# A change to a kernel

A Trainium2 kernel in Tile for eight cores. Each change is traced through the code before it is run; then its result is given, and at the end why.

## The reference

~~~python
import numpy as np
import jax
import jax.numpy as jnp
def _softmax(x, axis=-1):
    return jax.nn.softmax(x, axis=axis)
def _gelu(x):
    return jax.nn.gelu(x, approximate=True)
def _silu(x):
    return jax.nn.silu(x)
def _sigmoid(x):
    return jax.nn.sigmoid(x)
def _layernorm(x, axis=-1, eps=1e-05):
    m = jnp.mean(x, axis=axis, keepdims=True)
    v = jnp.var(x, axis=axis, keepdims=True)
    return (x - m) / jnp.sqrt(v + eps)
def _scatter_add(tgt, idx, src, axis=0):
    return tgt.at[idx].add(src)
def _segment_sum(src, seg, n):
    return jax.ops.segment_sum(src, seg, n)
kernel_name = 'mk_adj_resnorm_d2_adj_r2_6a0649'
def setup_float32(seed: int=0):
    np.random.seed(seed)
    _w = jnp.asarray
    def _rec_inputs():
        import jax
        import jax.numpy as jnp
        _gk = jax.random.key(0)
        x = -0.0002928 + 1 * jax.random.normal(jax.random.fold_in(_gk, 1), (2048, 256), jnp.float32)
        _a = jax.random.bernoulli(jax.random.fold_in(_gk, 2), 0.000976562, (2048, 2048))
        _a = jnp.logical_or(_a, jnp.swapaxes(_a, -1, -2))
        _a = jnp.logical_or(_a, jnp.eye(2048, dtype=bool))
        _af = _a.astype(jnp.float32)
        _af = _af * jax.random.uniform(jax.random.fold_in(_gk, 3), (2048, 2048), jnp.float32, 0.05, 5.41998)
        adj = _af
        return (x, adj)
    x, adj = _rec_inputs()
    def _L0_gnn_setup():
        import jax, jax.numpy as jnp
        import numpy as np
        N = 4096
        D = 256
        EPS = 1e-12
        key = jax.random.key(0)
        k1, k2 = jax.random.split(key)
        cur = jax.random.normal(k1, (N, D), dtype=jnp.float32)
        incidence_m = jax.random.normal(k2, (N, N), dtype=jnp.float32)
        return {'cur': cur, 'incidence_m': incidence_m}
    _L0_gnn_all = _L0_gnn_setup()
    _L0_gnn_in = {k: v for k, v in _L0_gnn_all.items() if k in ()}
    del _L0_gnn_all
    def _L1_gnn_setup():
        import jax, jax.numpy as jnp
        import numpy as np
        N = 3072
        D_IN = 256
        D_OUT = 256
        DENSITY = 0.005
        key = jax.random.key(0)
        ks = jax.random.split(key, 12)
        x = jax.random.normal(ks[0], (N, D_IN), dtype=jnp.float32)
        adj_a = (jax.random.uniform(ks[1], (N, N)) < DENSITY).astype(jnp.float32)
        adj_b = (jax.random.uniform(ks[2], (N, N)) < DENSITY).astype(jnp.float32)
        W_sa = jax.random.normal(ks[3], (D_IN, D_OUT), dtype=jnp.float32) * (1.414 / np.sqrt(D_IN + D_OUT))
        a_sa = jax.random.normal(ks[4], (1, 2 * D_OUT), dtype=jnp.float32) * (1.414 / np.sqrt(1 + 2 * D_OUT))
        stdv = 1.0 / np.sqrt(D_OUT)
        W_gcnb = jax.random.uniform(ks[5], (D_IN, D_OUT), minval=-stdv, maxval=stdv, dtype=jnp.float32)
        b_gcnb = jax.random.uniform(ks[6], (D_OUT,), minval=-stdv, maxval=stdv, dtype=jnp.float32)
        s = 1.0 / np.sqrt(2 * D_IN)
        Wa = jax.random.uniform(ks[7], (1, 2 * D_IN), minval=-s, maxval=s, dtype=jnp.float32)
        ba = jax.random.uniform(ks[8], (1,), minval=-s, maxval=s, dtype=jnp.float32)
        Wb = jax.random.uniform(ks[9], (1, 2 * D_IN), minval=-s, maxval=s, dtype=jnp.float32)
        bb = jax.random.uniform(ks[10], (1,), minval=-s, maxval=s, dtype=jnp.float32)
        return {'x': x, 'adj_a': adj_a, 'adj_b': adj_b, 'W_sa': W_sa, 'a_sa': a_sa, 'W_gcnb': W_gcnb, 'b_gcnb': b_gcnb, 'Wa': Wa, 'ba': ba, 'Wb': Wb, 'bb': bb}
    _L1_gnn_all = _L1_gnn_setup()
    _L1_gnn_in = {k: v for k, v in _L1_gnn_all.items() if k in ('W_sa', 'a_sa', 'W_gcnb', 'b_gcnb', 'Wa', 'ba', 'Wb', 'bb')}
    del _L1_gnn_all
    return {'x': x, 'adj': adj, 'L1_gnn_W_sa': _L1_gnn_in['W_sa'], 'L1_gnn_a_sa': _L1_gnn_in['a_sa'], 'L1_gnn_W_gcnb': _L1_gnn_in['W_gcnb'], 'L1_gnn_b_gcnb': _L1_gnn_in['b_gcnb'], 'L1_gnn_Wa': _L1_gnn_in['Wa'], 'L1_gnn_ba': _L1_gnn_in['ba'], 'L1_gnn_Wb': _L1_gnn_in['Wb'], 'L1_gnn_bb': _L1_gnn_in['bb']}
def reference_float32(x, adj, L1_gnn_W_sa, L1_gnn_a_sa, L1_gnn_W_gcnb, L1_gnn_b_gcnb, L1_gnn_Wa, L1_gnn_ba, L1_gnn_Wb, L1_gnn_bb):
    import jax
    import jax.numpy as jnp
    def _L0_gnn_ref(cur, incidence_m):
        import jax, jax.numpy as jnp
        import numpy as np
        N = 4096
        D = 256
        EPS = 1e-12
        mask = incidence_m > 0
        head = jax.lax.stop_gradient(mask.astype(incidence_m.dtype))
        head = head / jnp.maximum(jnp.sqrt(jnp.sum(head * head, axis=-1, keepdims=True)), EPS)
        inc = incidence_m + head
        edge_fea = inc @ cur
        edge_degree = jnp.sum(inc, axis=-1, keepdims=True)
        return edge_fea / edge_degree
    def _L1_gnn_ref(x, adj_a, adj_b, W_sa, a_sa, W_gcnb, b_gcnb, Wa, ba, Wb, bb):
        import jax, jax.numpy as jnp
        import numpy as np
        N = 3072
        D_IN = 256
        D_OUT = 256
        DENSITY = 0.005
        type_sum_a = adj_a @ x
        type_sum_b = adj_b @ x
        attn_a = jax.nn.sigmoid(jnp.concatenate([type_sum_a, x], axis=1) @ Wa.T + ba)
        attn_b = jax.nn.sigmoid(jnp.concatenate([type_sum_b, x], axis=1) @ Wb.T + bb)
        h = x @ W_sa
        Hd = h.shape[1]
        s_left = h @ a_sa[0, :Hd]
        s_right = h @ a_sa[0, Hd:]
        scores = s_left[:, None] + s_right[None, :]
        e = jnp.where(adj_a != 0, jnp.exp(-jax.nn.leaky_relu(scores, 0.01)), 0.0)
        attn = e / (jnp.sum(e, axis=1, keepdims=True) + 1e-05)
        x_a = attn @ h
        x_b = adj_b @ (x @ W_gcnb) + b_gcnb
        return jax.nn.sigmoid(attn_a * x_a + attn_b * x_b)
    x = _layernorm(x + _L0_gnn_ref(x, adj), axis=-1)
    x = _layernorm(x + _L1_gnn_ref(x, adj, adj, L1_gnn_W_sa, L1_gnn_a_sa, L1_gnn_W_gcnb, L1_gnn_b_gcnb, L1_gnn_Wa, L1_gnn_ba, L1_gnn_Wb, L1_gnn_bb), axis=-1)
    return x
_drawn_inputs = setup_float32
def setup_float32(seed=0):
    import zlib
    import numpy as np
    out = dict(_drawn_inputs(seed))
    spreads = {}
    factors = {'L1_gnn_a_sa': 2.986, 'L1_gnn_b_gcnb': 8.0}
    for name, (base, spread) in spreads.items():
        noise = np.random.default_rng([zlib.crc32(name.encode()), seed]).standard_normal(out[name].shape)
        drawn = base * np.exp(spread * noise) if base else spread * noise
        out[name] = jnp.asarray(drawn.astype(out[name].dtype))
    for name, factor in factors.items():
        out[name] = (out[name] * factor).astype(out[name].dtype)
    return out
def setup_inputs():
    return {k: jnp.asarray(v).astype(jnp.bfloat16) for k, v in setup_float32(0).items()}
def reference(**inputs):
    out = reference_float32(**{k: v.astype(jnp.float32) for k, v in inputs.items()})
    return jax.tree.map(lambda v: v.astype(jnp.bfloat16), out)
~~~

## The kernel

This version passes the check below.

~~~python
import math
from concourse import bass, mybir
from concourse.libnrt import PhysicalAddress, get_dma_mask_from_physical, logical_to_physical_core_id
F32 = mybir.dt.float32
BF16 = mybir.dt.bfloat16
ALU = mybir.AluOpType
ACT = mybir.ActivationFunctionType
ENG = mybir.EngineType
PSUM = bass.MemoryType.PSUM
GROUPS = [list(range(8))]
D = 256
PIECES = ((0, 0, 64), (0, 64, 128), (1, 0, 64), (1, 64, 128))
def input_shard_spec():
    return {"adj": (("core_a", "core_b", "hbm"), None)}
def kernel(tc, ins, outs):
    nc = tc.nc
    x, adj = ins["x"], ins["adj"]
    W_sa, a_sa = ins["L1_gnn_W_sa"], ins["L1_gnn_a_sa"]
    W_g, b_g = ins["L1_gnn_W_gcnb"], ins["L1_gnn_b_gcnb"]
    Wa, ba, Wb, bb = ins["L1_gnn_Wa"], ins["L1_gnn_ba"], ins["L1_gnn_Wb"], ins["L1_gnn_bb"]
    out = outs[0]
    V, S, G, T = nc.vector, nc.scalar, nc.gpsimd, nc.tensor
    AX = mybir.AxisListType.X
    with tc.tile_pool(name="c", bufs=1) as cp, tc.tile_pool(name="w", bufs=2) as wp, tc.tile_pool(
        name="ps", bufs=1, space=PSUM
    ) as pp, tc.manual_schedule(engines={ENG.PE, ENG.DVE, ENG.Activation, ENG.SP, ENG.Pool}):
        a0c = [cp.tile([128, 512], BF16, name=f"a0c{c}") for c in range(4)]
        a1h = [cp.tile([128, 1024], BF16, name=f"a1h{c}") for c in range(2)]
        a_nat = [[a[:] for a in a0c], [a1h[c // 2][:, (c % 2) * 512 : (c % 2 + 1) * 512] for c in range(4)]]
        m_nat = [[cp.tile([128, 512], BF16, name=f"m_nat{t}{c}") for c in range(4)] for t in range(2)]
        x_sb = [cp.tile([128, 4, 257], BF16, name=f"x_sb{c}") for c in range(4)]
        x_loc = cp.tile([128, 2, D], BF16, name="x_loc")
        wsa = cp.tile([128, 2, D], BF16, name="wsa")
        wsaT = cp.tile([128, 2, D], BF16, name="wsaT")
        wg = cp.tile([128, 2, 258], BF16, name="wg")
        wr2 = cp.tile([128, 2, 2], BF16, name="wr2")
        bg_row = cp.tile([1, 258], BF16, name="bg_row")
        a_row = cp.tile([1, 512], BF16, name="a_row")
        a_rep = cp.tile([128, 4, 128], BF16, name="a_rep")
        ones_m = cp.tile([128, 128], BF16, name="ones_m")
        ident = cp.tile([128, 128], BF16, name="ident")
        eps = cp.tile([128, 2], F32, name="eps")
        NH = cp.tile([128, 1], F32, name="NH")
        warm = cp.tile([128, 512], BF16, name="warm")
        dummy = cp.tile([128, 1], F32, name="dummy")
        at = cp.tile([128, 16, 256], BF16, name="at")
        nt = cp.tile([128, 16, 256], BF16, name="nt")
        edge = cp.tile([128, 16, 256], BF16, name="edge")
        eraw = cp.tile([128, 16, 256], BF16, name="eraw")
        sl_sb = cp.tile([128, 256], F32, name="sl_sb")
        et = cp.tile([128, 16, 256], BF16, name="et")
        x1p = [cp.tile([128, 258], BF16, name=f"x1p{t}") for t in range(2)]
        x1a = [cp.tile([128, 8, 130], BF16, name=f"x1a{t}") for t in range(2)]
        x1b = [cp.tile([128, 8, 128], BF16, name=f"x1b{t}") for t in range(2)]
        x1t = cp.tile([128, 2, 256], BF16, name="x1t")
        sr = [cp.tile([128, 8, 1], F32, name=f"sr{t}") for t in range(2)]
        msr = [cp.tile([128, 3, 8], F32, name=f"msr{t}") for t in range(2)]
        kmul = cp.tile([128, 3, 8], F32, name="kmul")
        th = cp.tile([128, 2, 2], F32, name="th")
        sg = cp.tile([128, 2, 2], F32, name="sg")
        isg = cp.tile([128, 2], F32, name="isg")
        den = cp.tile([128, 2], F32, name="den")
        ca = cp.tile([128, 2], F32, name="ca")
        wl_rep = cp.tile([128, 2, 128], BF16, name="wl_rep")
        pe = cp.tile([128, 2], F32, name="pe")
        uA = cp.tile([128, 2, 256], BF16, name="uA")
        e001 = cp.tile([128, 1], F32, name="e001")
        srl = cp.tile([128, 2], F32, name="srl")
        dj = cp.tile([128, 2], F32, name="dj")
        hp = [cp.tile([128, 258], BF16, name=f"hp{t}") for t in range(2)]
        hg = [cp.tile([128, 8, 258], BF16, name=f"hg{t}") for t in range(2)]
        o_loc = [cp.tile([128, D], BF16, name=f"o_loc{t}") for t in range(2)]
        og = [cp.tile([128, 8, D], BF16, name=f"og{t}") for t in range(2)]
        V.memset(warm[:], 0.0)
        for c in range(4):
            V.memset(x_sb[c][:, :, 256:257], 1.0)
        V.memset(eps[:], 1e-5)
        V.memset(NH[:], -0.5)
        for i, v in enumerate((-1.0, 1.0, -0.99)):
            V.memset(kmul[:, i, :], v)
        for t in range(2):
            V.memset(hp[t][:, 256:258], 1.0)
        V.memset(e001[:], math.exp(-0.01))
        V.memset(og[1][:], 0.0)
        xv = x.rearrange("(c q p) d -> c p q d", p=128, q=4)
        def load_a0(eng, c):
            eng.dma_start(a_nat[0][c], adj[0:128, c * 512 : (c + 1) * 512])
        def load_a1(eng, c):
            eng.dma_start(a1h[c][:], adj[128:256, c * 1024 : (c + 1) * 1024])
        def load_x(eng, c):
            eng.dma_start(x_sb[c][:, :, 0:256], xv[c])
        load_a0(nc.sync, 0)
        load_a0(S, 2)
        load_a0(nc.sync, 1)
        load_a0(S, 3)
        S.activation(dummy[:], eps[:, 0:1], ACT.Sqrt)
        load_a1(nc.sync, 0)
        load_a1(nc.sync, 1)
        load_x(nc.sync, 0)
        load_x(nc.sync, 1)
        nc.sync.dma_start(wsa[:], W_sa.rearrange("(k p) d -> p k d", p=128))
        load_x(nc.sync, 2)
        load_x(nc.sync, 3)
        pid = nc.sync.partition_id()
        nc.sync.dma_start(x_loc[:], x[bass.ds(pid * 256, 256), :].rearrange("(t p) d -> p t d", t=2))
        G.dma_start(a_row[:], a_sa[:, :])
        G.memset(ident[:], 1.0)
        G.affine_select(
            out=ident[:], in_=ident[:], pattern=[[1, 128]], compare_op=ALU.is_equal, fill=0.0, base=0,
            channel_multiplier=-1,
        )
        G.memset(ones_m[:], 1.0)
        G.memset(og[0][:], 0.0)
        coll = tc.collective(
            replica_groups=GROUPS,
            shared_outs=[x1a[0][:], x1b[0][:], x1a[1][:], x1b[1][:], hg[0][:], hg[1][:], og[0][:], og[1][:]], sems=10,
        )
        cc = coll.__enter__()
        nc.sync.dma_start(wg[:, :, 0:256], W_g.rearrange("(k p) d -> p k d", p=128))
        with nc.allow_non_contiguous_dma(reason="tiny"):
            for n, W in ((0, Wa), (1, Wb)):
                wv = W.rearrange("o (h k p) -> (o p) h k", p=128, k=2)
                nc.sync.dma_start(wg[:, :, 256 + n], wv[:, 0, :])
                nc.sync.dma_start(wr2[:, :, n], wv[:, 1, :])
            nc.sync.dma_start(bg_row[:, 0:256], b_g.rearrange("(o n) -> o n", o=1))
            nc.sync.dma_start(bg_row[:, 256:257], ba.rearrange("(o n) -> o n", o=1))
            nc.sync.dma_start(bg_row[:, 257:258], bb.rearrange("(o n) -> o n", o=1))
        def bank(name, n, dt=F32):
            return pp.tile([128, 512], dt, name=name, tag=f"b{n}")
        def warmup(n, w):
            for _ in range(n):
                T.matmul(w, warm[:, 0:128], warm[:, 0 : w.shape[-1]], start=True, stop=True, skip_group_check=True)
        trs, trs_at = {}, {}
        def a_tr(t, g, n, eng=S):
            tr = bank(f"tr{t}{g}", n)
            trs[t, g] = tr
            for q in range(4):
                T.matmul(
                    tr[:, q * 128 : (q + 1) * 128], a_nat[t][g][:, q * 128 : (q + 1) * 128], ident[:],
                    start=(q == 0), stop=(q == 3), skip_group_check=True,
                )
            js, sl = slice(4 * g, 4 * g + 4), slice(t * 128, (t + 1) * 128)
            trs_at[t, g] = lambda e: (e.copy if e is S else e.tensor_copy)(
                at[:, js, sl], tr[:].rearrange("p (q i) -> p q i", q=4)
            )
            if eng is not None:
                trs_at[t, g](eng)
        def m_tr(t, g, eng):
            tr = trs[t, g]
            for q in range(4):
                T.matmul(
                    tr[:, q * 128 : (q + 1) * 128], m_nat[t][g][:, q * 128 : (q + 1) * 128], dg[t][:],
                    start=False, stop=(q == 3), skip_group_check=True,
                )
            js, sl = slice(4 * g, 4 * g + 4), slice(t * 128, (t + 1) * 128)
            src = tr[:].rearrange("p (q i) -> p q i", q=4)
            if eng is S:
                S.copy(nt[:, js, sl], src)
            else:
                V.tensor_copy(nt[:, js, sl], src)
        def mm1(t, g):
            for q in range(4):
                j = 4 * g + q
                T.matmul(
                    acc[t][:, 0:257], nt[:, j, t * 128 : (t + 1) * 128], x_sb[g][:, q, :],
                    start=(j == 0), stop=(j == 15),
                )
        cn = [cp.tile([128, 4], F32, name=f"cn{t}") for t in range(2)]
        dg = [cp.tile([128, 128], BF16, name=f"dg{t}") for t in range(2)]
        rr = [cp.tile([128, 1], F32, name=f"rr{t}") for t in range(2)]
        def count(t, c):
            V.tensor_scalar(
                out=m_nat[t][c][:], in0=a_nat[t][c], scalar1=0.0, scalar2=0.0, op0=ALU.is_gt, op1=ALU.add,
                accum_out=cn[t][:, c : c + 1],
            )
        def ratio(t):
            cj = wp.tile([128, 4], F32, name="cj")
            cm = wp.tile([128, 1], F32, name="cm")
            V.tensor_scalar(
                out=cj[:], in0=cn[t][:], scalar1=2.5e-25, scalar2=0.0, op0=ALU.max, op1=ALU.add, accum_out=cm[:]
            )
            G.tensor_tensor(out=rr[t][:], in0=cm[:], in1=NH[:], op=ALU.pow)
        def diag(t):
            V.tensor_scalar(out=dg[t][:], in0=ident[:], scalar1=rr[t][:], scalar2=None, op0=ALU.mult)
        def big(t, g, eng=V):
            js, sl = slice(4 * g, 4 * g + 4), slice(t * 128, (t + 1) * 128)
            if eng is V:
                eng.tensor_scalar(
                    out=edge[:, js, sl], in0=at[:, js, sl], scalar1=0.0, scalar2=None, op0=ALU.not_equal
                )
            else:
                eng.tensor_scalar(
                    out=edge[:, js, sl], in0=at[:, js, sl], scalar1=0.0, scalar2=0.0, op0=ALU.is_equal,
                    op1=ALU.is_equal,
                )
        def ln1(t, fill=()):
            fill = list(fill)
            w = wp.tile([128, D], F32, name="w")
            deg = acc[t][:, 256:257]
            V.scalar_tensor_tensor(
                out=w[:], in0=x_loc[:, t, :], scalar=deg, in1=acc[t][:, 0:256], op0=ALU.mult, op1=ALU.add
            )
            e2 = wp.tile([128, 1], F32, name="e2")
            V.tensor_scalar(out=e2[:], in0=deg, scalar1=deg, scalar2=1e-5, op0=ALU.mult, op1=ALU.mult)
            st = wp.tile([128, 6], F32, name="st")
            mv = wp.tile([128, 2], F32, name="mv")
            V.bn_stats(out=st[:], in_=w[:])
            if fill:
                fill.pop(0)()
            V.bn_aggr(out=mv[:], in_=st[:])
            sd = wp.tile([128, 1], F32, name="sd")
            S.activation(sd[:], mv[:, 1:2], ACT.Sqrt, bias=e2[:])
            dot = wp.tile([128, 1], F32, name="dot")
            junk = wp.tile([128, D], F32, name="junk")
            V.scalar_tensor_tensor(
                out=junk[:], in0=w[:], scalar=mv[:, 0:1], in1=mi[:, 0:256], op0=ALU.subtract, op1=ALU.mult,
                accum_out=dot[:],
            )
            rs = wp.tile([128, 1], F32, name="rs")
            V.reciprocal(rs[:], sd[:])
            def high():
                V.tensor_scalar(out=x1p[t][:, 0:1], in0=dot[:], scalar1=rs[:], scalar2=None, op0=ALU.mult)
            if t == 0:
                high()
            V.tensor_scalar(
                out=x1p[t][:, 2:258], in0=w[:], scalar1=mv[:, 0:1], scalar2=rs[:], op0=ALU.subtract, op1=ALU.mult
            )
            if t == 1:
                high()
            V.scalar_tensor_tensor(
                out=x1p[t][:, 1:2], in0=dot[:], scalar=rs[:], in1=x1p[t][:, 0:1], op0=ALU.mult, op1=ALU.subtract
            )
        incs = {}
        def send(s, dst, src):
            incs[s] = incs.get(s, 0) + cc.remote_dma_broadcast_einops(
                dst, src, remote_sem=cc.sems[s], repeat="R p f -> S p R f"
            )
        def left_a(t):
            sl = slice(t * 128, (t + 1) * 128)
            tx = bank("tx", 5 if t == 0 else 4, BF16)
            for k in range(2):
                T.transpose(tx[:, k * 128 : (k + 1) * 128], x1p[t][:, 2 + k * 128 : 130 + k * 128], ident[:])
            (S.copy if t == 0 else V.tensor_copy)(x1t[:, :, sl], tx[:, 0:256].rearrange("p (k i) -> p k i", k=2))
        def left_b(t):
            for k in range(2):
                T.matmul(
                    sl_ps[:, t * 128 : (t + 1) * 128], wl_rep[:, k, :], x1t[:, k, t * 128 : (t + 1) * 128],
                    start=(k == 0), stop=(k == 1), skip_group_check=True,
                )
        def left_c(t):
            S.copy(sl_sb[:, t * 128 : (t + 1) * 128], sl_ps[:, t * 128 : (t + 1) * 128])
        wps = bank("wps", 0)
        warmup(4, wps[:])
        warmup(1, wps[:, 0:128])
        arp = bank("arp", 0)
        for g in (0, 2, 1, 3):
            a_tr(0, g, 1 + g)
            count(0, g)
        ratio(0)
        for b in range(4):
            T.matmul(
                arp[:, b * 128 : (b + 1) * 128], a_row[0:1, b * 128 : (b + 1) * 128], ones_m[0:1, :],
                start=(b == 0), stop=(b == 3), skip_group_check=True,
            )
        S.copy(a_rep[:], arp[:].rearrange("p (q i) -> p q i", q=4))
        count(1, 0)
        diag(0)
        big(0, 0, G)
        a_tr(1, 0, 6, eng=None)
        a_tr(1, 1, 5, eng=None)
        count(1, 1)
        count(1, 2)
        a_tr(1, 2, 7, eng=None)
        m_tr(0, 0, S)
        m_tr(0, 1, V)
        m_tr(0, 2, S)
        m_tr(0, 3, S)
        count(1, 3)
        ratio(1)
        big(0, 1, G)
        acc = [bank("acc0", 0), None]
        mm1(0, 0)
        a_tr(1, 3, 1, eng=None)
        wtp = bank("wtp", 2, BF16)
        for b in range(2):
            for k in range(2):
                T.transpose(
                    wtp[:, (2 * b + k) * 128 : (2 * b + k + 1) * 128], wsa[:, k, b * 128 : (b + 1) * 128], ident[:]
                )
        trs_at[1, 0](V)
        diag(1)
        trs_at[1, 1](V)
        S.copy(wsaT[:], wtp[:].rearrange("p (b d) -> p b d", b=2))
        trs_at[1, 2](S)
        trs_at[1, 3](S)
        big(1, 0, G)
        mm1(0, 1)
        mm1(0, 2)
        big(0, 2)
        m_tr(1, 0, V)
        mm1(0, 3)
        mi = bank("mi", 3)
        for b in range(2):
            T.matmul(mi[:, 0:256], a_rep[:, 2 + b, :], wsaT[:, b, :], start=(b == 0), stop=(b == 1))
        m_tr(1, 1, S)
        m_tr(1, 2, S)
        ln1(0)
        m_tr(1, 3, S)
        big(0, 3)
        acc[1] = bank("acc1", 6)
        mm1(1, 0)
        mm1(1, 1)
        mm1(1, 2)
        mm1(1, 3)
        send(0, x1a[0][:], x1p[0][:, 0:130])
        send(1, x1b[0][:], x1p[0][:, 130:258])
        def decay(t):
            G.tensor_tensor(out=srl[:, t : t + 1], in0=x1p[t][:, 0:1], in1=x1p[t][:, 1:2], op=ALU.add)
            G.tensor_tensor(out=dj[:, t : t + 1], in0=e001[:], in1=srl[:, t : t + 1], op=ALU.pow)
            G.tensor_copy(hp[t][:, 256:257], dj[:, t : t + 1])
        decay(0)
        phs = [None, None]
        def project(t):
            ph = phs[t] = bank("ph", 2)
            for k in range(2):
                T.matmul(
                    ph[:, 0:256], x1t[:, k, t * 128 : (t + 1) * 128], wsa[:, k, :], start=(k == 0), stop=(k == 1)
                )
        def share(t):
            if t == 0:
                S.activation(hp[t][:, 0:256], phs[t][:, 0:256], ACT.Copy, scale=dj[:, t : t + 1])
            else:
                V.tensor_scalar(
                    out=hp[t][:, 0:256], in0=phs[t][:, 0:256], scalar1=dj[:, t : t + 1], scalar2=None, op0=ALU.mult
                )
        left_a(0)
        wlp = bank("wlp", 4)
        for k in range(2):
            for b in range(2):
                T.matmul(
                    wlp[:, k * 128 : (k + 1) * 128], wsaT[:, b, k * 128 : (k + 1) * 128], a_rep[:, b, :],
                    start=(b == 0), stop=(b == 1),
                )
        S.copy(wl_rep[:], wlp[:, 0:256].rearrange("p (k d) -> p k d", k=2))
        project(0)
        sl_ps = bank("sl_ps", 5)
        left_b(0)
        fbs = [bank("fb0", 1), bank("fb1", 7)]
        for t in range(2):
            T.matmul(fbs[t][:, 0:258], ones_m[0:1, :], bg_row[:], start=True, stop=False, skip_group_check=True)
        UA = bank("UA", 0)
        def xs(t, r, k):
            return x1a[t][:, r, 2:130] if k == 0 else x1b[t][:, r, :]
        def mma(t, k):
            for r in range(8):
                T.matmul(
                    UA[:, k * 256 : (k + 1) * 256], xs(t, r, k), at[:, 2 * r + t, :],
                    start=(t == 0 and r == 0 and k == 0), stop=(t == 1 and r == 7), skip_group_check=True,
                )
        opened = set()
        def mme(t, h, rs, stop=False):
            for r in rs:
                T.matmul(
                    UE[h][:, 0:257], et[:, 2 * r + t, h * 128 : (h + 1) * 128], hg[t][:, r, 0:257],
                    start=h not in opened, stop=stop and r == rs[-1], skip_group_check=True,
                )
                opened.add(h)
        def escale(t):
            G.tensor_tensor(out=sr[t][:], in0=x1a[t][:, :, 0:1], in1=x1a[t][:, :, 1:2], op=ALU.add)
            G.tensor_tensor(
                out=msr[t][:], in0=kmul[:], in1=sr[t][:].rearrange("p r o -> p o r").to_broadcast([128, 3, 8]),
                op=ALU.mult,
            )
        def eexp(t, r):
            j = 2 * r + t
            S.activation(eraw[:, j, :], sl_sb[:], ACT.Exp, bias=msr[t][:, 2, r : r + 1], scale=-0.99)
        def emin(t, r, n=1):
            js = slice(2 * r + t, 2 * (r + n - 1) + t + 1, 2)
            V.tensor_tensor(out=et[:, js, :], in0=eraw[:, js, :], in1=edge[:, js, :], op=ALU.min)
        scs = {}
        def esum(t, r):
            sc = scs[t, r] = wp.tile([128, 2, 256], F32, name="sc2", bufs=3)
            for q in range(2):
                V.tensor_scalar(
                    out=sc[:, q, :], in0=sl_sb[:], scalar1=msr[t][:, 0, r + q : r + q + 1],
                    scalar2=msr[t][:, 1, r + q : r + q + 1], op0=ALU.max, op1=ALU.add,
                )
        def esum_pool(t, r):
            sc = scs[t, r] = wp.tile([128, 2, 256], F32, name="sc2", bufs=3)
            G.tensor_tensor(
                out=sc[:], in0=sl_sb[:].rearrange("p (o i) -> p o i", o=1).to_broadcast([128, 2, 256]),
                in1=sr[t][:, r : r + 2, :].to_broadcast([128, 2, 256]), op=ALU.add,
            )
        def eexp2(t, r):
            js = slice(2 * r + t, 2 * r + t + 3, 2)
            S.activation(eraw[:, js, :], scs[t, r][:], ACT.Exp, scale=-0.99)
        def emul(t, r):
            js = slice(2 * r + t, 2 * r + t + 3, 2)
            G.tensor_tensor(out=et[:, js, :], in0=eraw[:, js, :], in1=edge[:, js, :], op=ALU.mult)
        for i, ap in ((0, x1a[0]), (1, x1b[0])):
            cc.wait_inc(cc.sems[i], incs[i], acquire=[ap[:]])
        mma(0, 0)
        escale(0)
        left_c(0)
        ln1(1)
        share(0)
        S.activation(dummy[:], eps[:, 0:1], ACT.Exp)
        send(3, x1a[1][:], x1p[1][:, 0:130])
        send(4, x1b[1][:], x1p[1][:, 130:258])
        send(2, hg[0][:], hp[0][:])
        decay(1)
        def mma_k1(rs):
            for r in rs:
                T.matmul(
                    UA[:, 256:512], xs(0, r, 1), at[:, 2 * r, :], start=False, stop=False, skip_group_check=True,
                )
        left_a(1)
        mma_k1(range(0, 3))
        big(1, 1)
        big(1, 2)
        big(1, 3)
        left_b(1)
        left_c(1)
        project(1)
        for i, ap in ((3, x1a[1]), (4, x1b[1]), (2, hg[0])):
            cc.wait_inc(cc.sems[i], incs[i], acquire=[ap[:]])
        mma_k1(range(3, 8))
        slc = bank("slc", 3)
        for t in range(2):
            for k in range(2):
                T.matmul(
                    slc[:, t : t + 1], x1t[:, k, t * 128 : (t + 1) * 128], wl_rep[:, k, 0:1],
                    start=(t == 0 and k == 0), stop=(k == 1), skip_group_check=True,
                )
        for t in range(2):
            for k in range(2):
                T.matmul(
                    fbs[t][:, 256:258], x1t[:, k, t * 128 : (t + 1) * 128], wr2[:, k, :], start=False, stop=False,
                    skip_group_check=True,
                )
        mma(1, 0)
        mma(1, 1)
        UE = [bank("UE0", 6), bank("UE1", 4)]
        esum_pool(0, 2)
        share(1)
        send(5, hg[1][:], hp[1][:])
        cc.wait_inc(cc.sems[5], incs[5], acquire=[hg[1][:]])
        escale(1)
        eexp(0, 0)
        eexp(0, 1)
        esum(0, 4)
        eexp2(0, 4)
        emul(0, 4)
        emin(0, 0, 2)
        eexp2(0, 2)
        esum(0, 6)
        eexp2(0, 6)
        emul(0, 6)
        esum(1, 4)
        emin(0, 2, 2)
        eexp(1, 0)
        eexp(1, 1)
        eexp2(1, 4)
        emul(1, 4)
        esum(1, 6)
        S.activation(pe[:], slc[:, 0:2], ACT.Exp, scale=0.01)
        V.tensor_copy(uA[:], UA[:].rearrange("p (k i) -> p k i", k=2))
        emin(1, 0, 2)
        eexp(1, 2)
        eexp2(1, 6)
        emin(1, 2)
        eexp(1, 3)
        emin(1, 6, 2)
        emin(1, 3)
        mme(0, 0, (0, 1, 4, 5, 2, 3))
        mme(0, 1, (0, 1, 4, 5, 2, 3))
        mme(0, 0, (6, 7))
        for t in range(2):
            sl = slice(t * 128, (t + 1) * 128)
            for k in range(2):
                T.matmul(
                    fbs[t][:, 0:258], uA[:, k, sl], wg[:, k, :], start=False, stop=(k == 1), skip_group_check=True
                )
        mme(1, 0, (0, 1, 2))
        mme(0, 1, (6, 7))
        mme(1, 0, (4, 5, 6, 7, 3), stop=True)
        mme(1, 1, (0, 1, 2, 4, 5, 6, 7, 3), stop=True)
        for t in range(2):
            S.activation(th[:, t, :], fbs[t][:, 256:258], ACT.Tanh, scale=0.5)
        V.tensor_scalar(out=pe[:], in0=pe[:], scalar1=1e-5, scalar2=None, op0=ALU.mult)
        V.tensor_scalar(out=sg[:], in0=th[:], scalar1=0.5, scalar2=0.5, op0=ALU.mult, op1=ALU.add)
        V.tensor_scalar(out=isg[:], in0=sg[:, :, 0], scalar1=1e-15, scalar2=0.5, op0=ALU.max, op1=ALU.mult)
        t1s = []
        def other(t):
            t1 = wp.tile([128, D], F32, name="t1")
            V.tensor_scalar(
                out=t1[:], in0=fbs[t][:, 0:256], scalar1=sg[:, t, 1:2], scalar2=0.5, op0=ALU.mult, op1=ALU.mult
            )
            t1s.append(t1)
        other(0)
        V.reciprocal(isg[:], isg[:])
        y2s, mvs, rss = [None, None], [None, None], [None, None]
        def weight(t):
            V.scalar_tensor_tensor(
                out=den[:, t : t + 1], in0=UE[t][:, 256:257], scalar=pe[:, t : t + 1], in1=isg[:, t : t + 1],
                op0=ALU.add, op1=ALU.mult,
            )
            V.reciprocal(ca[:, t : t + 1], den[:, t : t + 1])
        def mix(t):
            t2 = wp.tile([128, D], F32, name="t2")
            V.scalar_tensor_tensor(
                out=t2[:], in0=t1s[t][:], scalar=den[:, t : t + 1], in1=UE[t][:, 0:256], op0=ALU.mult, op1=ALU.add
            )
            y2s[t] = t2
        def gate(t):
            t3 = wp.tile([128, D], F32, name="t3")
            S.activation(t3[:], y2s[t][:], ACT.Tanh, scale=ca[:, t : t + 1])
            y2s[t] = t3
        def residual(t):
            y2 = wp.tile([128, D], F32, name="y2")
            V.scalar_tensor_tensor(
                out=y2[:], in0=y2s[t][:], scalar=0.5, in1=x1p[t][:, 2:258], op0=ALU.mult, op1=ALU.add
            )
            y2s[t] = y2
        def moments(t):
            st = wp.tile([128, 6], F32, name="st2")
            mvs[t] = wp.tile([128, 2], F32, name="mv2")
            V.bn_stats(out=st[:], in_=y2s[t][:])
            if t == 1:
                finish(0)
            V.bn_aggr(out=mvs[t][:], in_=st[:])
            rss[t] = wp.tile([128, 1], F32, name="rs2")
            if t == 0:
                v = wp.tile([128, 1], F32, name="v2")
                V.tensor_scalar(out=v[:], in0=mvs[t][:, 1:2], scalar1=1e-5, scalar2=None, op0=ALU.add)
                G.tensor_tensor(out=rss[t][:], in0=v[:], in1=NH[:], op=ALU.pow)
            else:
                sd = wp.tile([128, 1], F32, name="sd2")
                S.activation(sd[:], mvs[t][:, 1:2], ACT.Sqrt, bias=eps[:, 0:1])
                def late():
                    V.reciprocal(rss[t][:], sd[:])
                return late
        def finish(t):
            V.tensor_scalar(
                out=o_loc[t][:], in0=y2s[t][:], scalar1=mvs[t][:, 0:1], scalar2=rss[t][:], op0=ALU.subtract,
                op1=ALU.mult,
            )
        weight(0)
        mix(0)
        gate(0)
        other(1)
        weight(1)
        residual(0)
        mix(1)
        gate(1)
        S.activation(dummy[:], eps[:, 0:1], ACT.Sqrt)
        moments(0)
        residual(1)
        moments(1)()
        finish(1)
        for arm in tc.SwitchCoreId([ENG.Pool]):
            me = arm.logical % 8
            dst = logical_to_physical_core_id(arm.logical - me, arm.node_id_4, trn_type="TRN2")
            pa = PhysicalAddress.from_phys(dst, node_id=arm.node_id_4)
            mask = get_dma_mask_from_physical(arm.pa.phys % 128, dst)
            for i, (t, lo, hi) in enumerate(PIECES):
                cc.remote_dma(
                    og[t][lo:hi, me, :], o_loc[t][lo:hi, :], remote_sem=cc.sems[6 + i], pid=pa.pnc,
                    routing_id=pa.rid, dma_engine_mask=mask,
                )
            if me == 0:
                total = 0
                for r in range(8):
                    src = logical_to_physical_core_id(arm.logical - me + r, arm.node_id_4, trn_type="TRN2")
                    total += bin(get_dma_mask_from_physical(src, dst)).count("1")
                for i, (t, lo, hi) in enumerate(PIECES):
                    cc.wait_inc(cc.sems[6 + i], total, acquire=[og[t][lo:hi]])
        coll.__exit__(None, None, None)
        ov = out.rearrange("(r t p) d -> t p r d", p=128, t=2)
        for t, lo, hi in PIECES:
            nc.sync.dma_start(ov[t][lo:hi], og[t][lo:hi])
~~~

## The check

Each version is built for the chip and then run in the instruction-level simulator with its race detector on. The run must end, and the outputs must be finite and agree with the reference within bounds. A version can fail by a data race, a semaphore race, a deadlock, NaN or inf, wrong values, a read of memory that it has not written, or a refusal by the build. The simulator fills memory that was never written with NaN and refuses most reads of bytes that still belong to an earlier tile. Tile gives a tile its slot at its first write; tiles of one tag take their slots in the order in which the code first writes them, while other ready work may be reordered; a deadlock over slots is found when the kernel is built.

## Change 1, to the kernel above

~~~diff
--- before.py
+++ after.py
@@ -1,4 +1,3 @@
-import math
 from concourse import bass, mybir
 from concourse.libnrt import PhysicalAddress, get_dma_mask_from_physical, logical_to_physical_core_id
 F32 = mybir.dt.float32
@@ -53,19 +52,17 @@
         x1a = [cp.tile([128, 8, 130], BF16, name=f"x1a{t}") for t in range(2)]
         x1b = [cp.tile([128, 8, 128], BF16, name=f"x1b{t}") for t in range(2)]
         x1t = cp.tile([128, 2, 256], BF16, name="x1t")
-        sr = [cp.tile([128, 8, 1], F32, name=f"sr{t}") for t in range(2)]
-        msr = [cp.tile([128, 3, 8], F32, name=f"msr{t}") for t in range(2)]
-        kmul = cp.tile([128, 3, 8], F32, name="kmul")
+        sr = [x1a[t][:, :, 0:2].bitcast(F32) for t in range(2)]
+        msr = [cp.tile([128, 8, 1], F32, name=f"msr{t}") for t in range(2)]
         th = cp.tile([128, 2, 2], F32, name="th")
         sg = cp.tile([128, 2, 2], F32, name="sg")
+        sgb = cp.tile([128, 2], F32, name="sgb")
         isg = cp.tile([128, 2], F32, name="isg")
         den = cp.tile([128, 2], F32, name="den")
         ca = cp.tile([128, 2], F32, name="ca")
         wl_rep = cp.tile([128, 2, 128], BF16, name="wl_rep")
         pe = cp.tile([128, 2], F32, name="pe")
         uA = cp.tile([128, 2, 256], BF16, name="uA")
-        e001 = cp.tile([128, 1], F32, name="e001")
-        srl = cp.tile([128, 2], F32, name="srl")
         dj = cp.tile([128, 2], F32, name="dj")
         hp = [cp.tile([128, 258], BF16, name=f"hp{t}") for t in range(2)]
         hg = [cp.tile([128, 8, 258], BF16, name=f"hg{t}") for t in range(2)]
@@ -76,11 +73,8 @@
             V.memset(x_sb[c][:, :, 256:257], 1.0)
         V.memset(eps[:], 1e-5)
         V.memset(NH[:], -0.5)
-        for i, v in enumerate((-1.0, 1.0, -0.99)):
-            V.memset(kmul[:, i, :], v)
         for t in range(2):
             V.memset(hp[t][:, 256:258], 1.0)
-        V.memset(e001[:], math.exp(-0.01))
         V.memset(og[1][:], 0.0)
         xv = x.rearrange("(c q p) d -> c p q d", p=128, q=4)
         def load_a0(eng, c):
@@ -93,7 +87,7 @@
         load_a0(S, 2)
         load_a0(nc.sync, 1)
         load_a0(S, 3)
-        S.activation(dummy[:], eps[:, 0:1], ACT.Sqrt)
+        S.preload_act_table_set("natural_log_exp_and_others")
         load_a1(nc.sync, 0)
         load_a1(nc.sync, 1)
         load_x(nc.sync, 0)
@@ -165,6 +159,7 @@
                     acc[t][:, 0:257], nt[:, j, t * 128 : (t + 1) * 128], x_sb[g][:, q, :],
                     start=(j == 0), stop=(j == 15),
                 )
+        srl = [x1p[t][:, 0:2].bitcast(F32) for t in range(2)]
         cn = [cp.tile([128, 4], F32, name=f"cn{t}") for t in range(2)]
         dg = [cp.tile([128, 128], BF16, name=f"dg{t}") for t in range(2)]
         rr = [cp.tile([128, 1], F32, name=f"rr{t}") for t in range(2)]
@@ -208,28 +203,20 @@
             if fill:
                 fill.pop(0)()
             V.bn_aggr(out=mv[:], in_=st[:])
-            sd = wp.tile([128, 1], F32, name="sd")
-            S.activation(sd[:], mv[:, 1:2], ACT.Sqrt, bias=e2[:])
+            lv = wp.tile([128, 1], F32, name="lv")
+            rs = wp.tile([128, 1], F32, name="rs")
+            S.activation(lv[:], mv[:, 1:2], ACT.Ln, bias=e2[:])
+            S.activation(rs[:], lv[:], ACT.Exp, scale=-0.5)
             dot = wp.tile([128, 1], F32, name="dot")
             junk = wp.tile([128, D], F32, name="junk")
             V.scalar_tensor_tensor(
                 out=junk[:], in0=w[:], scalar=mv[:, 0:1], in1=mi[:, 0:256], op0=ALU.subtract, op1=ALU.mult,
                 accum_out=dot[:],
             )
-            rs = wp.tile([128, 1], F32, name="rs")
-            V.reciprocal(rs[:], sd[:])
-            def high():
-                V.tensor_scalar(out=x1p[t][:, 0:1], in0=dot[:], scalar1=rs[:], scalar2=None, op0=ALU.mult)
-            if t == 0:
-                high()
             V.tensor_scalar(
                 out=x1p[t][:, 2:258], in0=w[:], scalar1=mv[:, 0:1], scalar2=rs[:], op0=ALU.subtract, op1=ALU.mult
             )
-            if t == 1:
-                high()
-            V.scalar_tensor_tensor(
-                out=x1p[t][:, 1:2], in0=dot[:], scalar=rs[:], in1=x1p[t][:, 0:1], op0=ALU.mult, op1=ALU.subtract
-            )
+            V.tensor_scalar(out=srl[t], in0=dot[:], scalar1=rs[:], scalar2=None, op0=ALU.mult)
         incs = {}
         def send(s, dst, src):
             incs[s] = incs.get(s, 0) + cc.remote_dma_broadcast_einops(
@@ -312,13 +299,11 @@
         mm1(1, 1)
         mm1(1, 2)
         mm1(1, 3)
-        send(0, x1a[0][:], x1p[0][:, 0:130])
+        send(0, x1a[0][:].bitcast(F32), x1p[0][:, 0:130].bitcast(F32))
         send(1, x1b[0][:], x1p[0][:, 130:258])
         def decay(t):
-            G.tensor_tensor(out=srl[:, t : t + 1], in0=x1p[t][:, 0:1], in1=x1p[t][:, 1:2], op=ALU.add)
-            G.tensor_tensor(out=dj[:, t : t + 1], in0=e001[:], in1=srl[:, t : t + 1], op=ALU.pow)
-            G.tensor_copy(hp[t][:, 256:257], dj[:, t : t + 1])
-        decay(0)
+            S.activation(dj[:, t : t + 1], srl[t], ACT.Exp, scale=-0.01)
+            S.activation(hp[t][:, 256:257], srl[t], ACT.Exp, scale=-0.01)
         phs = [None, None]
         def project(t):
             ph = phs[t] = bank("ph", 2)
@@ -327,12 +312,7 @@
                     ph[:, 0:256], x1t[:, k, t * 128 : (t + 1) * 128], wsa[:, k, :], start=(k == 0), stop=(k == 1)
                 )
         def share(t):
-            if t == 0:
-                S.activation(hp[t][:, 0:256], phs[t][:, 0:256], ACT.Copy, scale=dj[:, t : t + 1])
-            else:
-                V.tensor_scalar(
-                    out=hp[t][:, 0:256], in0=phs[t][:, 0:256], scalar1=dj[:, t : t + 1], scalar2=None, op0=ALU.mult
-                )
+            S.activation(hp[t][:, 0:256], phs[t][:, 0:256], ACT.Copy, scale=dj[:, t : t + 1])
         left_a(0)
         wlp = bank("wlp", 4)
         for k in range(2):
@@ -342,12 +322,13 @@
                     start=(b == 0), stop=(b == 1),
                 )
         S.copy(wl_rep[:], wlp[:, 0:256].rearrange("p (k d) -> p k d", k=2))
+        decay(0)
+        fbs = [bank("fb0", 1), bank("fb1", 7)]
+        for t in range(2):
+            T.matmul(fbs[t][:, 0:258], ones_m[0:1, :], bg_row[:], start=True, stop=False, skip_group_check=True)
         project(0)
         sl_ps = bank("sl_ps", 5)
         left_b(0)
-        fbs = [bank("fb0", 1), bank("fb1", 7)]
-        for t in range(2):
-            T.matmul(fbs[t][:, 0:258], ones_m[0:1, :], bg_row[:], start=True, stop=False, skip_group_check=True)
         UA = bank("UA", 0)
         def xs(t, r, k):
             return x1a[t][:, r, 2:130] if k == 0 else x1b[t][:, r, :]
@@ -366,56 +347,53 @@
                 )
                 opened.add(h)
         def escale(t):
-            G.tensor_tensor(out=sr[t][:], in0=x1a[t][:, :, 0:1], in1=x1a[t][:, :, 1:2], op=ALU.add)
-            G.tensor_tensor(
-                out=msr[t][:], in0=kmul[:], in1=sr[t][:].rearrange("p r o -> p o r").to_broadcast([128, 3, 8]),
-                op=ALU.mult,
-            )
-        def eexp(t, r):
+            G.tensor_scalar(out=msr[t][:], in0=sr[t], scalar1=-0.99, scalar2=None, op0=ALU.mult)
+        def eexp(t, r, lo=0, hi=256):
             j = 2 * r + t
-            S.activation(eraw[:, j, :], sl_sb[:], ACT.Exp, bias=msr[t][:, 2, r : r + 1], scale=-0.99)
-        def emin(t, r, n=1):
+            S.activation(eraw[:, j, lo:hi], sl_sb[:, lo:hi], ACT.Exp, bias=msr[t][:, r, :], scale=-0.99)
+        def emin(t, r, n=1, lo=0, hi=256):
             js = slice(2 * r + t, 2 * (r + n - 1) + t + 1, 2)
-            V.tensor_tensor(out=et[:, js, :], in0=eraw[:, js, :], in1=edge[:, js, :], op=ALU.min)
+            V.tensor_tensor(out=et[:, js, lo:hi], in0=eraw[:, js, lo:hi], in1=edge[:, js, lo:hi], op=ALU.min)
         scs = {}
         def esum(t, r):
             sc = scs[t, r] = wp.tile([128, 2, 256], F32, name="sc2", bufs=3)
             for q in range(2):
                 V.tensor_scalar(
-                    out=sc[:, q, :], in0=sl_sb[:], scalar1=msr[t][:, 0, r + q : r + q + 1],
-                    scalar2=msr[t][:, 1, r + q : r + q + 1], op0=ALU.max, op1=ALU.add,
-                )
-        def esum_pool(t, r):
-            sc = scs[t, r] = wp.tile([128, 2, 256], F32, name="sc2", bufs=3)
+                    out=sc[:, q, :], in0=sl_sb[:], scalar1=sr[t][:, r + q, :], scalar2=0.0, op0=ALU.add, op1=ALU.max
+                )
+        def esum_pool(t, r, n, lo, hi):
+            sc = scs[t, r] = wp.tile([128, n, hi - lo], F32, name="sc4", bufs=1)
             G.tensor_tensor(
-                out=sc[:], in0=sl_sb[:].rearrange("p (o i) -> p o i", o=1).to_broadcast([128, 2, 256]),
-                in1=sr[t][:, r : r + 2, :].to_broadcast([128, 2, 256]), op=ALU.add,
-            )
-        def eexp2(t, r):
-            js = slice(2 * r + t, 2 * r + t + 3, 2)
-            S.activation(eraw[:, js, :], scs[t, r][:], ACT.Exp, scale=-0.99)
+                out=sc[:], in0=sl_sb[:, lo:hi].rearrange("p (o i) -> p o i", o=1).to_broadcast([128, n, hi - lo]),
+                in1=sr[t][:, r : r + n, :].to_broadcast([128, n, hi - lo]), op=ALU.add,
+            )
+        def eexp2(t, r, n=2, lo=0, hi=256):
+            js = slice(2 * r + t, 2 * (r + n - 1) + t + 1, 2)
+            S.activation(eraw[:, js, lo:hi], scs[t, r][:], ACT.Exp, scale=-0.99)
         def emul(t, r):
             js = slice(2 * r + t, 2 * r + t + 3, 2)
             G.tensor_tensor(out=et[:, js, :], in0=eraw[:, js, :], in1=edge[:, js, :], op=ALU.mult)
         for i, ap in ((0, x1a[0]), (1, x1b[0])):
             cc.wait_inc(cc.sems[i], incs[i], acquire=[ap[:]])
-        mma(0, 0)
+        def mma_k(t, k, rs):
+            for r in rs:
+                T.matmul(
+                    UA[:, k * 256 : (k + 1) * 256], xs(t, r, k), at[:, 2 * r + t, :],
+                    start=(t == 0 and r == 0 and k == 0), stop=(t == 1 and r == 7), skip_group_check=True,
+                )
+        mma_k(0, 0, range(0, 5))
         escale(0)
+        ln1(1)
         left_c(0)
-        ln1(1)
+        for r in range(4):
+            eexp(0, r, 0, 128)
         share(0)
-        S.activation(dummy[:], eps[:, 0:1], ACT.Exp)
-        send(3, x1a[1][:], x1p[1][:, 0:130])
+        decay(1)
+        send(3, x1a[1][:].bitcast(F32), x1p[1][:, 0:130].bitcast(F32))
         send(4, x1b[1][:], x1p[1][:, 130:258])
         send(2, hg[0][:], hp[0][:])
-        decay(1)
-        def mma_k1(rs):
-            for r in rs:
-                T.matmul(
-                    UA[:, 256:512], xs(0, r, 1), at[:, 2 * r, :], start=False, stop=False, skip_group_check=True,
-                )
         left_a(1)
-        mma_k1(range(0, 3))
+        mma_k(0, 0, range(5, 8))
         big(1, 1)
         big(1, 2)
         big(1, 3)
@@ -424,7 +402,7 @@
         project(1)
         for i, ap in ((3, x1a[1]), (4, x1b[1]), (2, hg[0])):
             cc.wait_inc(cc.sems[i], incs[i], acquire=[ap[:]])
-        mma_k1(range(3, 8))
+        mma_k(0, 1, range(0, 8))
         slc = bank("slc", 3)
         for t in range(2):
             for k in range(2):
@@ -441,64 +419,65 @@
         mma(1, 0)
         mma(1, 1)
         UE = [bank("UE0", 6), bank("UE1", 4)]
-        esum_pool(0, 2)
+        emin(0, 0, 4, 0, 128)
+        esum_pool(0, 0, 4, 128, 256)
         share(1)
         send(5, hg[1][:], hp[1][:])
         cc.wait_inc(cc.sems[5], incs[5], acquire=[hg[1][:]])
         escale(1)
-        eexp(0, 0)
-        eexp(0, 1)
         esum(0, 4)
         eexp2(0, 4)
         emul(0, 4)
-        emin(0, 0, 2)
-        eexp2(0, 2)
         esum(0, 6)
+        eexp2(0, 0, 4, 128, 256)
         eexp2(0, 6)
         emul(0, 6)
         esum(1, 4)
-        emin(0, 2, 2)
+        emin(0, 0, 4, 128, 256)
+        esum(1, 6)
         eexp(1, 0)
         eexp(1, 1)
         eexp2(1, 4)
         emul(1, 4)
-        esum(1, 6)
+        emin(1, 0, 2)
         S.activation(pe[:], slc[:, 0:2], ACT.Exp, scale=0.01)
         V.tensor_copy(uA[:], UA[:].rearrange("p (k i) -> p k i", k=2))
-        emin(1, 0, 2)
         eexp(1, 2)
+        eexp(1, 3)
         eexp2(1, 6)
-        emin(1, 2)
-        eexp(1, 3)
+        emin(1, 2, 2)
         emin(1, 6, 2)
-        emin(1, 3)
-        mme(0, 0, (0, 1, 4, 5, 2, 3))
-        mme(0, 1, (0, 1, 4, 5, 2, 3))
-        mme(0, 0, (6, 7))
+        mme(0, 0, (0, 1, 2, 3, 4, 5, 6, 7))
+        mme(0, 1, (0, 1, 2, 3))
         for t in range(2):
             sl = slice(t * 128, (t + 1) * 128)
             for k in range(2):
                 T.matmul(
                     fbs[t][:, 0:258], uA[:, k, sl], wg[:, k, :], start=False, stop=(k == 1), skip_group_check=True
                 )
-        mme(1, 0, (0, 1, 2))
-        mme(0, 1, (6, 7))
-        mme(1, 0, (4, 5, 6, 7, 3), stop=True)
-        mme(1, 1, (0, 1, 2, 4, 5, 6, 7, 3), stop=True)
+        mme(1, 0, (0, 1, 4, 5, 2, 3, 6, 7), stop=True)
+        mme(0, 1, (4, 5, 6, 7))
+        mme(1, 1, (0, 1, 4, 5, 2, 3, 6, 7), stop=True)
         for t in range(2):
-            S.activation(th[:, t, :], fbs[t][:, 256:258], ACT.Tanh, scale=0.5)
+            S.activation(th[:, t, :], fbs[t][:, 256:258], ACT.Exp, scale=-1.0)
+        S.activation(dummy[:], eps[:, 0:1], ACT.Tanh)
         V.tensor_scalar(out=pe[:], in0=pe[:], scalar1=1e-5, scalar2=None, op0=ALU.mult)
-        V.tensor_scalar(out=sg[:], in0=th[:], scalar1=0.5, scalar2=0.5, op0=ALU.mult, op1=ALU.add)
-        V.tensor_scalar(out=isg[:], in0=sg[:, :, 0], scalar1=1e-15, scalar2=0.5, op0=ALU.max, op1=ALU.mult)
-        t1s = []
+        V.tensor_scalar(out=sg[:], in0=th[:], scalar1=1e15, scalar2=1.0, op0=ALU.min, op1=ALU.add)
+        V.reciprocal(sgb[:], sg[:, :, 1])
+        V.tensor_scalar(out=isg[:], in0=sg[:, :, 0], scalar1=2.0, scalar2=None, op0=ALU.mult)
+        t1s = [wp.tile([128, D], F32, name=f"t1{t}") for t in range(2)]
         def other(t):
-            t1 = wp.tile([128, D], F32, name="t1")
-            V.tensor_scalar(
-                out=t1[:], in0=fbs[t][:, 0:256], scalar1=sg[:, t, 1:2], scalar2=0.5, op0=ALU.mult, op1=ALU.mult
-            )
-            t1s.append(t1)
+            if t == 0:
+                V.tensor_scalar(
+                    out=t1s[t][:], in0=fbs[t][:, 0:256], scalar1=sgb[:, t : t + 1], scalar2=0.5, op0=ALU.mult,
+                    op1=ALU.mult,
+                )
+            else:
+                V.tensor_scalar(
+                    out=t1s[t][:], in0=fbs[t][:, 0:256], scalar1=sgb[:, t : t + 1], scalar2=0.5, op0=ALU.mult,
+                    op1=ALU.mult,
+                )
         other(0)
-        V.reciprocal(isg[:], isg[:])
         y2s, mvs, rss = [None, None], [None, None], [None, None]
         def weight(t):
             V.scalar_tensor_tensor(
~~~

### Trace

1. Hunks in order.
- `import math`, `kmul`, `e001`, the `srl` tile, and the `sr` tiles go. `sr[t]` becomes an F32 view of columns 0:2 of `x1a[t]`, `msr[t]` becomes [128,8,1], and `sgb` is new.
- The memsets of `kmul` and `e001` go. The Sqrt warm-up becomes `S.preload_act_table_set(...)`.
- `srl[t]` becomes an F32 view of `x1p[t][:, 0:2]`.
- `ln1` uses Ln then Exp, and one F32 write replaces the high/low pair.
- `send(0)` and `send(3)` go as F32 views. `decay` moves from Pool to ScalarE, and `share(1)` moves to ScalarE.
- `fbs` (banks b1, b7) opens before `project(0)`.
- `escale` and `esum` get new forms; `esum_pool` (new tag `sc4`), `eexp2`, `eexp` and `emin` get new forms with column ranges.
- `mma_k` replaces `mma(0, 0)` and `mma_k1`. The exponent section and the `mme` order are rearranged.
- The gates use Exp plus a reciprocal. `t1s` gets two tags.

2. Removed names. `math` was used only for `e001`. `kmul` was read only in the old `escale`, and `e001` only in the old `decay`. `mma_k1` has no remaining caller; both calls became `mma_k`. No dangling name remains.

3. Are the F32 views aligned and in range? An `x1p[t]` row is 258 × 2 = 516 bytes, and columns 0:2 are bytes 0..3. In `x1a[t]` one rank's row is 130 × 2 = 260 bytes, so rank r starts at 260r: 0, 1040 for r=4, 1820 for r=7, all multiples of 4. The Trainium skill asks for a start at a multiple of the element size, and padded tile bases keep that. The view has 8 elements with step 65. `send` moves [128,65] into [128,8,65], the same bytes as before.

4. Who writes those bytes? `V.tensor_scalar(out=srl[t], ...)` writes x1p bytes 0..3, and `out=x1p[t][:, 2:258]` writes the rest. Both precede `send(0)` and `send(3)`, which read columns 0:130. `xs` reads only 2:130 as BF16, so nothing reads half a float. A BF16 pair viewed as F32 is finite whenever its upper half is finite, so the copy creates no NaN.

5. Does VectorE read `x1a` unordered now? `esum` takes `scalar1=sr[t][:, r + q, :]` directly, where it used to go through `msr`. The wait is `cc.wait_inc(cc.sems[i], incs[i], acquire=[ap[:]])` over all of `x1a[0]`, and later `x1a[1]`. PE already reads `x1a` behind that acquire, so it likely orders readers on other engines too, and the view lies inside the acquired tile. Nothing writes `x1a` afterwards.

6. `ln1` arithmetic. `lv = ln(var + e2)` and `rs = exp(-0.5·lv)` give 1/sqrt(var + e2). The argument is positive: `e2 = 1e-5·deg²`, with positive degrees. `dot·rs` is now kept in F32 in place of two BF16 parts. The scratch `lv`, `rs` uses two slots for two calls. Ln and Exp share the set named in the preload, as the Trainium skill's table-set list says. The preload call's own body is not printed.

7. ScalarE order around `ln1(1)`: `wl_rep` copy, `decay(0)`, Ln, Exp, `left_c(0)`, four `eexp(0, r, 0, 128)`, `share(0)`, `decay(1)`. Can it cycle? Ln waits for VectorE and `acc[1]`, which PE finished before the collective wait. The `eexp` calls wait for `msr[0]` from Pool, whose `escale(0)` needs only `x1a[0]`. `share(0)` needs `project(0)`, already ahead on PE, and `dj` from `decay(0)`. PE's `left_a(1)` needs x1p[1] from VectorE, which needs `rs`. PE's `project(1)` waits for `share(0)` to free b2. No edge runs back to a later instruction.

8. Values of `decay` and `share`: exp(-0.01·srl) equals the old power of e^-0.01. `hp[t][:, 256:257]` and `dj` are written before `send(2)` and `send(5)`; `hp[t]` column 257 keeps its memset. `share(1)` reads PSUM on ScalarE, a legal port.

9. Banks. b1: tr00, tr13, fb0. b7: tr12, fb1. The last readers of tr13 and tr12 are the ScalarE `m_tr(1, 3)` and `m_tr(1, 2)` copies, which are ahead of everything that needs fbs. b2: tr01, wtp, ph, ph. b5: tr11, tx, sl_ps. b4: tr03, wlp, tx, UE1. b3: tr02, mi, slc; `mi` is last read in `ln1(1)`, and slc is written after. b6: tr10, acc1, UE0. First-write order matches code order.

10. UA accumulation. Only t=0, r=0, k=0 has start; ranks 0..4, then 5..7 of k=0, then 0..7 of k=1. Column 256 is first written with its bit clear, so it overwrites, as the Trainium skill states for a bank cleared by one `first_mm`. Then `mma(1, 0)` and `mma(1, 1)` add. All 32 products appear once.

11. Index trips. `emin(0, 0, 4, 0, 128)` has js = slice(0, 7, 2): j = 0, 2, 4, 6. `eexp(0, r, 0, 128)` for r = 0..3 writes those j, low half. `esum_pool(0, 0, 4, 128, 256)` makes [128,4,128], `eexp2(0, 0, 4, 128, 256)` writes the high half, and the second `emin` covers it. Low-half `edge` comes from `big(0, 0)` and `big(0, 1)`, high-half from `big(1, 0)` and `big(1, 1)`. For t=0, r=4..7 comes from two `emul`. For t=1: `emin(1, 0, 2)` j=1,3; `emin(1, 2, 2)` j=5,7; `emul(1, 4)` j=9,11; `emin(1, 6, 2)` j=13,15. Every `et` block is written for both halves.

12. The raw forms. The pool sum has no clamp, but `emin` against 0 or 1 gives min(exp(-0.99s), 1)·edge. `esum` gives max(sl+sr, 0), the same as max(sl, -sr)+sr. With `sl` and `sr` each of standard deviation near 3, exp stays far from overflow.

13. Slots of `sc2` (three): (0,4), (0,6), (1,4), then (1,6). The fourth waits for `eexp2(0, 4)`. Is that blocked? VectorE reaches `esum(1, 6)` after the high-half `emin`, which itself waits for `eexp2(0, 0, 4, ...)`, later on ScalarE than `eexp2(0, 4)`. So the slot is already free. That `eexp2` needs `esum_pool`, ahead of `send(5)` on Pool. `sc4` has one user. `share(1)` precedes the ScalarE exponent work, so semaphore 5 can fill on all cores.

14. `mme`: h=0 gets t=0 r 0..7, then t=1 all, with stop on 7. h=1 gets 0..3, 4..7, then t=1 all. `opened` starts each once; UE0 and UE1 are separate banks. The fbs matmuls interleave in other banks. PE waits on `uA` before `mme(1, 0)`, while VectorE's copy needs only UA and earlier VectorE work, which never waits for `mme`.

15. Gates: `sg = min(exp(-z), 1e15) + 1`, `sgb = 1/sg_b`, `isg = 2·sg_a`, equal to the old 2/σ. Logits have standard deviation near 3, so exp(-z) is finite. `other` multiplies by `sgb·0.5`, as before. `sg[:, :, 1]` is a [128,2] strided read, legal on VectorE. `t1s` gains about 2 KiB and `sc4` 2 KiB; the listed tiles total well under 208 KiB.

16. Weighing. No fault was found. The riskiest new access is VectorE and Pool reading `sr[t]` inside remotely written `x1a[t]`; it is closed by `acquire=[ap[:]]`. Remaining doubt lies with the unseen preload call and the view's builder support. The forecast is a pass.

Verdict before the run: it passes the check (chance of passing: 83 in 100).

### Result

The version passed the check.

## Why change 1 passed

A near version produced NaN or inf:

~~~text
concourse.bass_interp.WorkerFailure: Worker process crashed during simulation: 7 (exit code 1)
Worker 7 raised bass_rust.NonfiniteError: x1p0_143 has 1 nan elements, 0.006009615384615385%
~~~

From that version to this one:

~~~diff
--- before.py
+++ after.py
@@ -300,5 +300,5 @@
         mm1(1, 2)
         mm1(1, 3)
-        send(0, x1a[0][:], x1p[0][:, 0:130])
+        send(0, x1a[0][:].bitcast(F32), x1p[0][:, 0:130].bitcast(F32))
         send(1, x1b[0][:], x1p[0][:, 130:258])
         def decay(t):
@@ -390,5 +390,5 @@
         share(0)
         decay(1)
-        send(3, x1a[1][:], x1p[1][:, 0:130])
+        send(3, x1a[1][:].bitcast(F32), x1p[1][:, 0:130].bitcast(F32))
         send(4, x1b[1][:], x1p[1][:, 130:258])
         send(2, hg[0][:], hp[0][:])
~~~

The risk is in what type each access gives to two bytes. `V.tensor_scalar(out=srl[t], ...)` stores one F32 over columns 0:2 of `x1p[t]`, so the low half of a finite float sits in a BF16 column. Those 16 bits are arbitrary, and when the eight exponent bits are all ones with a nonzero fraction, they read as a BF16 NaN.

The near version sent `x1p[0][:, 0:130]` as BF16. Its message names `x1p0_143` with 1 NaN element, 0.006009615384615385%. That is 1 of 16640 = 128 × 130, exactly the elements of that send. The message does not name the instruction, but no other printed read of `x1p[0]` has that size, so it is `send(0, ...)`.

Here both `send(0, ...)` and `send(3, ...)` use `.bitcast(F32)` on source and destination. The same 260 bytes per partition travel as 65 floats: the first is the statistic, and the other 64 each pair two finite BF16 values, the upper one deciding the exponent. The receiver reads the statistic only through `sr[t]`, also F32, and `xs` starts at column 2.

The rule, from the message and the two lines that differ, is that in a send like this one the simulator refuses non-finite elements in the type by which the send reads them. The old code stored two separate BF16 numbers, so a BF16 send was finite there.

On a chip. No chip run of this version is shown, and a pass in the simulator leaves that open.

The trace in hindsight. Step 4 decided it: "nothing reads half a float" holds because both sends are F32 views. It tested pairs read as F32, and did not spell out that a BF16 send would read the low half of the statistic as its own element.

Step 13 is false in "`share(1)` precedes the ScalarE exponent work": four `eexp(0, r, 0, 128)` calls, r = 0 to 3, stand before `share(0)`, as step 7 itself lists. They do not wait for semaphore 5, so its conclusion stands.

Steps 12 and 15 rest on guessed standard deviations near 3. Step 6 left the preload body open. The pass settles, for this build and simulation, the preload call and the F32 views named in step 16.

To carry over. When a change stores an F32 in two BF16 columns of a tile, check that every access covering those columns, copies and remote sends included, uses the F32 view, because the low half can be a BF16 NaN that the simulator refuses.
